# A change to a kernel

A Trainium2 kernel in raw Bass. Each change is traced through the code before it is run; then its result is given, and at the end why.

## The inputs

The reference program's inputs, by name, type and shape:

~~~text
x: float32 [64, 256, 256]
ctx_768: float32 [64, 77, 192]
L0_xattn_Wq: float32 [256, 512]
L0_xattn_Wk: float32 [192, 512]
L0_xattn_Wv: float32 [192, 512]
L0_xattn_Wo: float32 [512, 256]
L0_xattn_bo: float32 [256]
L0_ffn_sim_matrix: float32 [256, 16]
L0_ffn_gates: float32 [16]
L0_ffn_q_proj: float32 [16, 256, 64]
L0_ffn_k_proj: float32 [16, 256, 64]
L0_ffn_v_proj: float32 [16, 256, 64]
L0_ffn_o_proj: float32 [16, 64, 256]
~~~

## The kernel

This version passes the check below. Parts that the changes do not touch are left out, as marked.

~~~python
import concourse.bass as bass
from concourse import mybir
from concourse.alu_op_type import AluOpType as ALU
from contextlib import ExitStack
F32 = mybir.dt.float32
F32R = mybir.dt.float32r
U32 = mybir.dt.uint32
ACT = mybir.ActivationFunctionType
AX = mybir.AxisListType
def xattn_moe_kernel(nc, x, ctx_in, Wq, Wk, Wv, Wo, bo, sim_matrix, gates, q_proj, k_proj, v_proj, o_proj, out, rw_dram):
    B, T, C = x.shape
    NC, DC = ctx_in.shape[1:]
    P = 128
    NT = T // P
    CC = C // P
    INNER = Wq.shape[1]
    D = 64
    H = INNER // D
    HC = INNER // P
    GB = 3
    GROUPS = (B + GB - 1) // GB
    KEYS = GB * NC
    KP = KEYS + KEYS % 2
    TK = KP // 2
    HN = H * NC
    PC = (HN + P - 1) // P
    REST = HN - (PC - 1) * P
    E = sim_matrix.shape[1]
    QKV = 3 * D
    EP = E // 2
# ... lines 31 to 37 left out
    A_BANKS = 3
# ... lines 39 to 51 left out
    B_XT, B_QKV = 0, 2
    B_FILLS, B_BANKS = B_QKV + NT * EP, 3
    C_QK, C_S, C_PT, C_PV = 0, 1, 2, 3
# ... lines 55 to 65 left out
    def at(per_batch, n, which):
        return per_batch * n + which + 1
# ... lines 68 to 109 left out
    with es:
        def sb(name, shape, dt=F32):
            return es.enter_context(nc.sbuf_tensor(name, shape, dt))
        def split(name, shape):
            return sb(name + "_hi", shape, F32R), sb(name + "_lo", shape, F32R)
        def sem(name):
            return es.enter_context(nc.semaphore(name))
# ... lines 117 to 135 left out
        x2_tiles = [x2_first, *[late_tiles[:, k * NT * C:(k + 1) * NT * C].rearrange("p (t c) -> p t c", t=NT) for k in range(2)]]
# ... lines 137 to 147 left out
        both = sb("both", [P, 2, 2, KP], F32R)
        only = sb("only", [P, 2, 2, KP], F32R)
        draft = sb("draft", [P, 2, 4 * C], F32R)
        gq = sb("gq", [P, HC, CC, 2, 2 * NC], F32R)
        uo = sb("uo", [P, PC, 2, C], F32R)
        s_max = sb("s_max", [P, 2 * NT, HB])
        pT_hi = sb("pT_hi", [P, PC * T], F32R)
        pT_lo = sb("pT_lo", [P, PC * T], F32R)
        pT = [w_[:, :].rearrange("p (a b) -> p a b", a=PC) for w_ in (pT_hi, pT_lo)]
        p_sum = sb("p_sum", [P, 2, 2, NT, HB])
        x2T = split("x2T", [P, CC, T])
        rw_all = sb("rw_all", [P, EP, T])
# ... lines 160 to 174 left out
        q_rows = sb("q_rows", [P, T], F32R)
        m2 = sb("m2", [P, NT])
        p2_sum = sb("p2_sum", [P, 2, NT])
        mix = sb("mix", [P, EP, T])
        mixs = split("mixs", [P, EP, T])
        y = mix[:, EP - NT:EP, :]
        rwT = mix[0:E, 0, :]
# ... lines 182 to 191 stand in the diff
        banks_a = [es.enter_context(nc.psum_tensor(f"bank_a{k}", [P, 512], F32)) for k in range(A_BANKS)]
        banks_b = [es.enter_context(nc.psum_tensor(f"bank_b{k}", [P, 512], F32)) for k in range(B_BANKS)]
        banks_c = [es.enter_context(nc.psum_tensor(f"bank_c{k}", [P, 512], F32)) for k in range(2)]
        def bank_a(slot):
            return banks_a[A_ORDER.index(slot) % A_BANKS]
        def first_bank(kind, f):
            return banks_a[OPENING.index((kind, f)) % A_BANKS]
# ... lines 199 to 206 left out
        def bank_pt(n, k):
            return bank_a(f"PT{k}") if n else first_bank("pT", k)
        def bank_b(fill):
# ... lines 210 to 216 stand in the diff
        y_fill, y_evac = sem("y_fill"), sem("y_evac")
        ct_fill, ct_hi, ct_evac = sem("ct_fill"), sem("ct_hi"), sem("ct_evac")
        kv_fill, kv_hi, kv_evac = sem("kv_fill"), sem("kv_hi"), sem("kv_evac")
        g_fill, g_hi, g_evac = sem("g_fill"), sem("g_hi"), sem("g_evac")
        u_fill, u_hi, u_evac = sem("u_fill"), sem("u_hi"), sem("u_evac")
        g_in, u_in = sem("g_in"), sem("u_in")
        draft_out = [sem(f"draft_out{k}") for k in range(4)]
        first_out = [sem(f"first_out{k}") for k in range(FIRST_Dblock)]
        wq_fill, wq_hi = sem("wq_fill"), sem("wq_hi")
        b_fill, b_hi, b_evac = sem("b_fill"), sem("b_hi"), sem("b_evac")
        rT_fill, y2_fill, y2_evac = sem("rT_fill"), sem("y2_fill"), sem("y2_evac")
        c_fill, c_hi, c_evac = sem("c_fill"), sem("c_hi"), sem("c_evac")
        x_in, ct_in, y_out = sem("x_in"), sem("ct_in"), sem("y_out")
        ln_stats = [sem(f"ln_stats{k}") for k in (1, 2)]
        ln_var = [sem(f"ln_var{k}") for k in (1, 2)]
        ln_pow = [sem(f"ln_pow{k}") for k in (1, 2)]
        ln_done = [sem(f"ln_done{k}") for k in (1, 2)]
        rn_step = sem("rn_step")
        xb_ready = sem("xb_ready")
        s_max_ready, p_exp, p_sum_ready, p_ready = sem("s_max_ready"), sem("p_exp"), sem("p_sum_ready"), sem("p_ready")
        top_ready, idx_ready = sem("top_ready"), sem("idx_ready")
        pool_step = sem("pool_step")
        g_ready, e_ready, w_ready, w_sum_ready = sem("g_ready"), sem("e_ready"), sem("w_ready"), sem("w_sum_ready")
# ... lines 240 to 246 stand in the diff
        pad_done = sem("pad_done")
        uo_rows = [sem(f"uo_rows{k}") for k in range(HB)]
        acc_opened = sem("acc_opened")
        ln_shift = [sem(f"ln_shift{k}") for k in (1, 2)]
        passed = sem("passed")
# ... lines 252 to 257 left out
        u_dram = nc.dram_tensor("u_dram", (GROUPS, GB, HN, 2 * C), F32, kind="Internal").ap()
        def apart(eng):
            eng.sem_inc(passed, 1)
        SP_COLS = EP * T // 2
        stage = [*[mix[:, k * EP // 2:(k + 1) * EP // 2, :].rearrange("p a b -> p (a b)") for k in range(2)],
# ... lines 263 to 265 left out
        def proj_piece(ep):
            cols = slice(E + 2 * ep * QKV, E + 2 * (ep + 1) * QKV)
            loads = [(lambda s, k=k: s[:, 0:2 * QKV * CC].rearrange("p (k e x) -> p k e x", k=3, e=2)[:, k, :, :],
                      w_[2 * ep:2 * ep + 2, :, :].rearrange("e (p a) d -> p e (a d)", a=CC))
                     for k, w_ in enumerate((q_proj, k_proj, v_proj))]
# ... lines 271 to 273 left out
        def output_piece(k):
            heads = slice(k * HB, (k + 1) * HB)
            hi = wo[:, heads, :].rearrange("p a b -> p (a b)")
            return ([(lambda s, r=r: s[r * D:(r + 1) * D, 0:HB * C].rearrange("p (h c) -> p h c", h=HB),
                      Wo.rearrange("(h d) c -> d h c", h=H)[:, heads, :]) for r in range(2)],
                    [(hi, lambda s: s[:, 0:HB * C])],
                    [(hi[rows, e * C:(e + 1) * C], hi[rows, e * C:(e + 1) * C], lambda s, rows=rows, e=e: s[rows, e * C:(e + 1) * C])
                     for e in range(HB) for rows in [slice(D, P) if e % 2 == 0 else slice(0, D)]])
        def chunked_piece(dst, src, n):
            cols = n * src.shape[2]
            hi, lo = [t.rearrange("p a b -> p (a b)") for t in dst]
            return ([(lambda s: s[:, 0:cols].rearrange("p (a b) -> p a b", a=n), src)], [(hi, lambda s: s[:, 0:cols])],
                    [(lo, hi, lambda s: s[:, 0:cols])])
        def context_piece(dst, src):
            hi, lo = dst
# ... lines 289 to 313 left out
        def _(sp):
            def load_x(n):
                if n:
                    sp.wait_ge(xb_ready, at(1, n - 1, 0))
                    sp.wait_ge(ln_done[0], at(NT, n - 1, NT - 1))
                sp.dma_start(xt[:, :, :], x[n, :, :].rearrange("(t p) c -> p t c", p=P)).then_inc(x_in, 16)
            def load_ctx(gm):
                if gm:
                    sp.wait_ge(ct_fill, at(1, gm - 1, 0))
                rows = ctx_in[GB * gm:min(GB * gm + GB, B), :, :].rearrange("b k d -> (b k) d")
                for k in range(2):
                    keys = slice(k * TK, min((k + 1) * TK, rows.shape[0]))
                    count = keys.stop - keys.start
                    if count > 0:
                        sp.dma_start(ct[0:count, k, 0:DC], rows[keys, :]).then_inc(ct_in, 16)
                        sp.dma_start(ct[0:count, k, DC:2 * P], rows[keys, P:DC]).then_inc(ct_in, 16)
            def store_g(gm, f):
                sp.wait_ge(g_evac, at(H, gm, f))
# ... lines 332 to 336 left out
            def store_u(gm, f):
                hc, slot, at_k = f // 2, (H + f) % FIRST_Dblock, DRAFT[SLOT["u", f]]
                src, out_sem = (dblock[at_k], draft_out[at_k]) if gm else (first_dblock[slot], first_out[slot])
                sp.wait_ge(u_evac, at(H, gm, f))
                for b, k0, k1, row in u_rows(f):
                    if gm or b:
                        sp.dma_start(u_dram[gm, b, :, :].rearrange("(h k) x -> k h x", h=H)[k0:k1, 2 * hc:2 * hc + 2, :],
                                     src[row:row + k1 - k0, :].bitcast(F32).rearrange("p (h x) -> p h x", h=2)
                                     ).then_inc(out_sem, 16)
            def first_u(f):
                sp.wait_ge(u_evac, at(H, 0, f))
                for e, row, chunk, p0, count in first_rows(f):
                    sp.dma_start(uo[p0:p0 + count, chunk, :, :].rearrange("p l c -> p (l c)").bitcast(F32),
                                 first_dblock[(H + f) % FIRST_Dblock][row:row + count, e * 2 * C:(e + 1) * 2 * C].bitcast(F32)
                                 ).then_inc(uo_rows[f // 2], 16)
            def load_g(n):
                gm, b = n // GB, n % GB
                if gm:
                    for k in range(4):
                        if stored(k, step_of(gm, "g", H - 1), SLOT["g", H - 1], True):
                            sp.wait_ge(draft_out[k], stored(k, step_of(gm, "g", H - 1), SLOT["g", H - 1], True))
                else:
                    for k in range(FIRST_Dblock):
                        sp.wait_ge(first_out[k], first_stored(H)[k])
                sp.wait_ge(s_fill, at(2 * NT, n - 1, 3))
                sp.dma_start(gq[:, :, :, :, :].rearrange("p a b c d -> p (a b c d)").bitcast(F32), g_dram[gm, b, :, :]).then_inc(g_in, 16)
            def load_u(n):
                gm, b = n // GB, n % GB
                if gm:
                    for k in range(4):
                        sp.wait_ge(draft_out[k], stored(k, step_of(gm, "u", H - 1), SLOT["u", H - 1], True))
                else:
                    for k in range(FIRST_Dblock):
                        sp.wait_ge(first_out[k], first_stored(2 * H)[k])
                sp.wait_ge(y_fill, at(1, n - 1, 0))
                full = (PC - 1) * P
                sp.dma_start(uo[:, 0:PC - 1, :, :].rearrange("p a b c -> p a (b c)").bitcast(F32),
                             u_dram[gm, b, 0:full, :].rearrange("(a p) x -> p a x", p=P)).then_inc(u_in, 16)
# ... lines 375 to 382 stand in the diff
                    held = [p for p in range(k) if STAGE[p] == STAGE[k]]
                    if held:
                        sp.wait_ge(wt_ready, held[-1] + 1)
                    elif STAGE[k] >= 3:
                        sp.wait_ge(wq_twice, 2 * CC)
                    for view, src in PIECES[k][0]:
                        sp.dma_start(view(stage[STAGE[k]]), src).then_inc(wt_in[STAGE[k]], 16)
            load_weights(range(0, 1))
            load_x(0)
            sp.dma_start(wq_rows[:, :, :], Wq.rearrange("(a p) i -> p a i", p=P)).then_inc(wq_in, 16)
# ... lines 393 to 395 left out
            sp.dma_start(sim_raw[:, :, :], sim_matrix.rearrange("(p a) e -> p a e", a=CC)).then_inc(small_in, 16)
            sp.dma_start(sig[:, :], gates.partition_broadcast(P)).then_inc(small_in, 16)
            sp.dma_start(bo_all[:, :], bo.partition_broadcast(P)).then_inc(small_in, 16)
# ... lines 399 to 433 left out
            for kind, f in (("rows", 0), ("u", 0), ("u", 1), ("rows", 2), ("u", 2), ("u", 3), ("rows", 4), ("rows", 6), ("u", 4), ("u", 5),
                            ("u", 6), ("u", 7)):
                if kind == "rows":
# ... lines 437 to 456 left out
            load_u(2)
            load_x(3)
            turn(0, "L1")
# ... lines 460 to 466 stand in the diff
                nc.tensor.matmul(dst, lhs[1], rhs[0], start=start, stop=False)
                nc.tensor.matmul(dst, lhs[0], rhs[1], start=False, stop=False)
                return nc.tensor.matmul(dst, lhs[0], rhs[0], start=False, stop=stop)
            def part(pair, *at_):
                return [t[at_] for t in pair]
            def freed(slot, i):
                for back in range(A_BANKS, 3 * len(A_ORDER), A_BANKS):
# ... lines 474 to 478 left out
                    elif held == "Y":
                        if on(at_step + 1) and at_step >= 0:
                            return pe.wait_ge(y_evac, at(1, at_step + 1, 0))
# ... lines 482 to 490 left out
            def first_taken(kind, f):
                if kind == "xT":
                    pe.wait_ge(xt_evac, at(1, f, 0))
                elif kind == "y":
                    pe.wait_ge(y_evac, at(1, 0, 0))
                elif kind == "s":
                    pe.wait_ge(p_exp, at(2 * NT, f // (2 * NT), f % (2 * NT)))
                elif kind == "pT":
# ... lines 499 to 545 left out
            def j_k(gm, hc):
# ... lines 547 to 549 left out
                context_product(bank_job(gm, "k", hc)[:, keys], wk, slice(hc * P, (hc + 1) * P), keys).then_inc(kv_fill, 1)
            def j_v(gm, hc):
                weights(gm, W_V)
                keys = slice(0, KP)
                context_product(bank_job(gm, "v", hc)[:, keys], wv, slice(hc * P, (hc + 1) * P), keys).then_inc(kv_fill, 1)
            def j_g(gm, f):
# ... lines 556 to 559 left out
                for e in range(2):
                    dst, w_ = bank_job(gm, "g", f)[:, e * KP:e * KP + keys.stop], wq[:, 2 * hc + e, cc * P:(cc + 1) * P]
# ... lines 562 to 564 left out
            def j_u(gm, f):
# ... lines 566 to 569 left out
                for e in range(2):
                    dst, w_ = bank_job(gm, "u", f)[0:keys.stop - keys.start, e * C:(e + 1) * C], wo[:, 2 * hc + e, :]
# ... lines 572 to 574 left out
            def a_s(n, j):
                half, t = j // 2, j % 2
# ... lines 577 to 587 left out
            def a_pT(n, k):
                if k == 0:
                    pe.wait_ge(p_ready, at(2, n, 1))
                for t, chunk in ([(0, c) for c in range(PC - 1)], [(t, PC - 1) for t in range(NT)], [(1, c) for c in range(PC - 1)])[k]:
                    rows, col = (REST, t) if chunk == PC - 1 else (P, chunk)
# ... lines 593 to 595 left out
            def a_y(n, t):
# ... lines 597 to 605 left out
                for chunk in range(PC):
                    rows = slice(0, REST if chunk == PC - 1 else P)
                    last = product(bank_a("Y")[:, t * C:(t + 1) * C],
                                   [w_[rows, chunk, t * P:(t + 1) * P] for w_ in pT],
                                   [uo[rows, chunk, k, :] for k in range(2)], chunk == 0, chunk == PC - 1)
                if t == NT - 1:
                    last.then_inc(y_fill, 1)
            def query_weights():
                pe.wait_ge(wq_twice, 2 * CC)
                for k in range(HB):
                    for e in range(2):
                        for cc in range(CC):
                            last = nc.tensor.transpose((banks_b[1:3] + banks_c)[k][:, e * C + cc * P:e * C + (cc + 1) * P],
# ... lines 619 to 627 left out
            def b_qkv(n, j):
                fill, ep, t = B_QKV + j, j // NT, j % NT
                ring_b(n, fill)
                weights(n, W_QKV + ep)
                if ep == 0:
# ... lines 633 to 635 left out
                lo = 0 if ep == 0 else E + 2 * ep * QKV
                cols = slice(lo, E + 2 * (ep + 1) * QKV)
                for cc in range(CC):
                    last = product(bank_b(fill)[:, 0:cols.stop - lo], part(x2T, slice(None), cc, slice(t * P, (t + 1) * P)),
                                   part(wqkv, slice(None), cc, cols), cc == 0, cc == CC - 1)
# ... lines 641 to 647 stand in the diff
                last.then_inc(c_fill, 1)
            def c_s(n):
                pe.wait_ge(rwT_ready, at(1, n, 0))
# ... lines 651 to 658 stand in the diff
                pe.wait_ge(p2_ready, at(NT, n, NT - 1))
                for k in range(3):
                    last = nc.tensor.transpose(bank_c(C_PT)[:, k * P:(k + 1) * P], p2[:, k * P:(k + 1) * P], ident[:, :])
                last.then_inc(c_fill, 1)
            def c_rT(n):
# ... lines 664 to 667 left out
                for t in range(NT):
                    last = nc.tensor.transpose(bank_rT[0:E, t * P:(t + 1) * P], rw[:, t, :], ident[:, :])
                last.then_inc(rT_fill, 1)
            def c_pv(n):
# ... lines 672 to 692 stand in the diff
                for cc in range(CC):
                    last = nc.tensor.matmul(bank_b(0)[:, 0:E], ones[:, :], sim_sq[:, cc, :], start=cc == 0, stop=cc == CC - 1)
                last.then_inc(sim_norm, 1)
            pe.wait_ge(consts, 4)
            for k, (kind, f) in enumerate(OPENING):
# ... lines 698 to 717 left out
                elif kind == "pT":
# ... lines 719 to 736 left out
            def step(i):
                nxt, ahead, now, before, earlier = i + 2, i + 1, i, i - 1, i - 2
                def do(n, fn, *k):
                    if on(n):
                        fn(n, *k)
                def fill(slot, n, fn, *k):
                    if on(n):
                        freed(slot, i)
                        fn(n, *k)
                do(before, b_qkv, 6)
# ... lines 747 to 765 stand in the diff
                fill("PT1", ahead, a_pT, 1)
                do(before, b_qkv, 13)
                fill("PT2", ahead, a_pT, 2)
# ... lines 769 to 771 left out
                do(now, b_xT, 0)
                do(now, b_xT, 1)
                turn(i, "M1")
# ... lines 775 to 785 stand in the diff
                turn(i, "L1")
                do(now, b_qkv, 3)
                do(before, c_pv)
# ... lines 789 to 826 left out
        def _(act):
            copy = ACT.Copy
# ... lines 829 to 838 left out
            def a_xT(n):
                act.wait_ge(xt_fill, at(1, n, 0))
                nc.scalar.activation(xT[0][:, :, :].rearrange("p a b -> p (a b)"), bank_xt(n)[:, :], copy).then_inc(xt_hi, 1)
            keys = slice(0, KEYS)
            def j_ct(gm):
# ... lines 844 to 849 left out
                nc.scalar.activation(cT[1][D:P, 1, keys], src[D:P, 1, keys], copy).then_inc(ct_hi, 1)
            def stacks(src, k, cols):
# ... lines 852 to 854 left out
                nc.scalar.activation(both[0:D, k, 1, cols], src[D:P, cols], copy).then_inc(kv_hi, 1)
# ... lines 856 to 871 left out
            def draft_free(gm, kind, f):
# ... lines 873 to 881 left out
                if at_k >= 2 and on(i - 2):
                    act.wait_ge(y2_fill, at(1, i - 2, 0))
                return dblock[at_k]
            def j_g(gm, f):
# ... lines 886 to 892 left out
                nc.scalar.activation(dst[:, 0], src.rearrange("p h (b k) -> p h b k", b=GB), copy).then_inc(g_hi, 1)
            def first_g(f):
# ... lines 895 to 900 left out
                nc.scalar.activation(dst[:, 0, :, 1:GB], src[:, :, NC:KEYS].rearrange("p h (b k) -> p h b k", b=GB - 1), copy).then_inc(g_hi, 1)
            def j_u(gm, f):
# ... lines 903 to 912 left out
                nc.scalar.activation(dst[:, 0], bank_job(gm, "u", f)[0:TK, :].rearrange("p (h c) -> p h c", h=2), copy).then_inc(u_hi, 1)
            def a_exp(n, j):
                half, t = j // 2, j % 2
# ... lines 916 to 921 left out
            def a_pT(n, k):
                act.wait_ge(pt_fill, at(3, n, k))
                if k == 1:
                    nc.scalar.activation(pT[0][0:REST, PC - 1, :], bank_pt(n, 1)[0:REST, 0:T], copy).then_inc(pt_hi, 1)
                else:
                    t = k // 2
                    nc.scalar.activation(pT[0][:, 0:PC - 1, t * P:(t + 1) * P],
                                         bank_pt(n, k)[:, :].rearrange("p (a b) -> p a b", a=PC - 1), copy).then_inc(pt_hi, 1)
            def b_xT(n, t):
                act.wait_ge(b_fill, b_at(n, B_XT + t))
                nc.scalar.activation(x2T[0][:, :, t * P:(t + 1) * P], bank_b(B_XT + t)[:, 0:CC * P].rearrange("p (a b) -> p a b", a=CC),
                                     copy).then_inc(b_hi, 1)
# ... lines 934 to 936 left out
            def b_first(n, t):
# ... lines 938 to 943 left out
                for e in range(2):
                    last = nc.scalar.activation(acc[:, t, e, :], bank_b(B_QKV + t)[:, E + e * QKV:E + (e + 1) * QKV], copy,
# ... lines 946 to 957 left out
            def ln2_b(n):
# ... lines 959 to 962 left out
                if n > 1:
                    act.wait_ge(mix_lo, at(4, n - 2, 1))
                ln_b(1, n, x2_tiles[n % 3], x2n)
            def c_part(n, fill, dst, src):
                act.wait_ge(c_fill, c_at(n, fill))
                nc.scalar.activation(dst, src, copy).then_inc(c_hi, 1)
            def c_qk(n):
# ... lines 970 to 978 stand in the diff
                    act.wait_ge(c_evac, c_read(n, C_S) - NT + 1 + t)
# ... lines 980 to 989 stand in the diff
                    act.wait_ge(mix_lo, at(4, n - 1, 0))
                nc.scalar.activation(rwT[:, :], bank_rT[0:E, 0:T], copy).then_inc(rwT_ready, 1)
                act.wait_ge(rwT_ready, at(1, n, 0))
                nc.scalar.dma_start(rw_dram[:, :], rwT[:, :]).then_inc(rwT_out, 16)
            def c_rw(n):
                act.wait_ge(rwT_out, 16 * (n + 1))
                if n:
                    act.wait_ge(mix_ready, at(4, n - 1, 3))
                else:
                    act.wait_ge(wt_ready, len(PIECES))
                for k in range(2):
                    nc.scalar.dma_start(rw_all[k * D:(k + 1) * D, :, :],
                                        rw_dram[:, :].rearrange("(a k) t -> k a t", k=2)[k].partition_broadcast(D)).then_inc(rw_all_in, 16)
            def c_pv(n):
# ... lines 1004 to 1009 stand in the diff
                if kind == "ct":
                    j_ct(f)
                    if f == 0:
# ... lines 1013 to 1028 left out
                elif kind == "pT":
# ... lines 1030 to 1050 left out
            def step(i):
                nxt, ahead, now, before, earlier = i + 2, i + 1, i, i - 1, i - 2
                def do(n, fn, *k):
                    if on(n):
                        fn(n, *k)
# ... lines 1056 to 1126 left out
        def _(dve):
# ... lines 1128 to 1168 left out
            def ln2_a(n):
                dve.wait_ge(y_evac, at(1, n, 0))
# ... lines 1171 to 1181 left out
            def flat(pair, *at_):
                return [t[at_].rearrange("p a b -> p (a b)") for t in pair]
            def a_xT(n):
                hi, lo = flat(xT, slice(None), slice(None), slice(None))
                dve.wait_ge(xt_hi, at(1, n, 0))
                V.tensor_tensor(lo, bank_xt(n)[:, :], hi.bitcast(F32), ALU.subtract).then_inc(xt_evac, 1)
# ... lines 1188 to 1205 left out
            def first_g(f):
                src = bank_job(0, "g", f)[:, 0:2 * KP].rearrange("p (h x) -> p h x", h=2)
                hi, lo = [gq[:, f // 2, f % 2, k, :].rearrange("p (h k) -> p h k", h=2) for k in range(2)]
                V.tensor_tensor(lo, src[:, :, 0:NC], hi.bitcast(F32), ALU.subtract)
                dst = first_dblock[f % FIRST_Dblock][:, 0:GB * 4 * NC].rearrange("p (b l h k) -> p l h b k", b=GB, l=2, h=2)
                V.tensor_tensor(dst[:, 1, :, 1:GB], src[:, :, NC:KEYS].rearrange("p h (b k) -> p h b k", b=GB - 1),
                                dst[:, 0, :, 1:GB].bitcast(F32), ALU.subtract).then_inc(g_evac, 1)
            def j_g(gm, f):
# ... lines 1214 to 1219 left out
                V.tensor_tensor(dst[:, 1], src.rearrange("p h (b k) -> p h b k", b=GB), dst[:, 0].bitcast(F32),
                                ALU.subtract).then_inc(g_evac, 1)
            def j_u(gm, f):
                dve.wait_ge(u_hi, at(H, gm, f))
                dst = (dblock[DRAFT[SLOT["u", f]]] if gm else first_dblock[(H + f) % FIRST_Dblock])[0:TK, :].rearrange("p (h l c) -> p l h c", h=2, l=2)
                V.tensor_tensor(dst[:, 1], bank_job(gm, "u", f)[0:TK, :].rearrange("p (h c) -> p h c", h=2), dst[:, 0].bitcast(F32),
                                ALU.subtract).then_inc(u_evac, 1)
# ... lines 1227 to 1230 left out
            def a_psum(n, half):
                dve.wait_ge(p_exp, at(2 * NT, n, 2 * half + 1))
                if n:
                    dve.wait_ge(p_ready, at(2, n - 1, half))
                V.reciprocal(p_sum[:, half, 1, :, :], p_sum[:, half, 0, :, :]).then_inc(p_sum_ready, 1)
            def a_pT(n, k):
                dve.wait_ge(pt_hi, at(3, n, k))
                if k == 1:
                    V.tensor_tensor(pT[1][0:REST, PC - 1, :], bank_pt(n, 1)[0:REST, 0:T], pT[0][0:REST, PC - 1, :].bitcast(F32),
                                    ALU.subtract).then_inc(pt_evac, 1)
                else:
                    cols = slice(k // 2 * P, (k // 2 + 1) * P)
                    V.tensor_tensor(pT[1][:, 0:PC - 1, cols], bank_pt(n, k)[:, :].rearrange("p (a b) -> p a b", a=PC - 1),
                                    pT[0][:, 0:PC - 1, cols].bitcast(F32), ALU.subtract).then_inc(pt_evac, 1)
            def a_y(n):
                dve.wait_ge(y_fill, at(1, n, 0))
                dve.wait_ge(xb_ready, at(1, n, 0))
                V.tensor_tensor(x2_tiles[n % 3][:, :, :].rearrange("p a b -> p (a b)"), bank_a("Y")[:, :],
                                xb[:, :, :].rearrange("p a b -> p (a b)"), ALU.add).then_inc(y_evac, 1)
            def b_xT(n, t):
                dve.wait_ge(b_hi, at(NT, n, t))
                V.tensor_tensor(x2T[1][:, :, t * P:(t + 1) * P], bank_b(B_XT + t)[:, 0:CC * P].rearrange("p (a b) -> p a b", a=CC),
                                x2T[0].bitcast(F32)[:, :, t * P:(t + 1) * P], ALU.subtract).then_inc(b_evac, 1)
            def b_z(n, t):
# ... lines 1255 to 1257 left out
                V.scalar_tensor_tensor(z[:, t, :], bank_b(B_QKV + t)[:, 0:E], rn[:, 2, t:t + 1], sig[:, :],
                                       ALU.mult, ALU.subtract).then_inc(top_ready, 1)
# ... lines 1260 to 1271 left out
            def b_wsum(n):
                dve.wait_ge(w_ready, at(1, n, 0))
                V.tensor_reduce(w_sum[:, 0, :], w[:, :, :], AX.X, ALU.add).then_inc(w_sum_ready, 1)
                dve.wait_ge(w_sum_ready, at(2, n, 0))
                V.reciprocal(w_sum[:, 1, :], w_sum[:, 0, :]).then_inc(w_sum_ready, 1)
            def b_qkv(n, j):
                fill, ep, t = B_QKV + j, j // NT, j % NT
                dve.wait_ge(b_fill, b_at(n, fill))
                for k in range(2):
                    e = 2 * ep + k
                    src = bank_b(fill)[:, k * QKV:(k + 1) * QKV]
                    if ep == 1:
# ... lines 1284 to 1286 left out
                    V.scalar_tensor_tensor(acc[:, t, k, :], src, rw[:, t, e:e + 1], acc[:, t, k, :],
                                           ALU.mult, ALU.add).then_inc(b_evac, 1)
            def c_part(n, fill, which, pair, src):
                dve.wait_ge(c_hi, at(2, n, which))
# ... lines 1291 to 1297 stand in the diff
                dve.wait_ge(c_fill, c_at(n, C_S))
                apart(dve)
                for t in range(NT):
                    keys = slice(t * P, t * P + (t + 1) * P)
                    V.tensor_tensor_reduce(out=p2[:, keys], in0=bank_c(C_S)[:, keys], in1=causal[:, T - (t + 1) * P:T],
# ... lines 1303 to 1309 stand in the diff
                dve.wait_ge(p2_sum_ready, at(1, n, 0))
                for t in range(NT):
                    keys = slice(t * P, t * P + (t + 1) * P)
                    V.tensor_scalar(p2[:, keys], p2[:, keys], p2_sum[:, 1, t:t + 1], None, ALU.mult).then_inc(p2_ready, 1)
            def c_mix(n, j):
# ... lines 1315 to 1327 stand in the diff
                    if kind == "ct":
                        j_ct(gm)
                    elif kind == "k":
# ... lines 1331 to 1337 left out
            def step(i):
                nxt, ahead, now, before, earlier = i + 2, i + 1, i, i - 1, i - 2
                def do(n, fn, *k):
                    if on(n):
                        fn(n, *k)
# ... lines 1343 to 1355 left out
                do(nxt, ln1_a)
                do(now, b_norm, 1)
                do(ahead, a_psum, 1)
# ... lines 1359 to 1365 stand in the diff
                do(ahead, a_pT, 1)
                do(before, b_qkv, 13)
                do(ahead, a_pT, 2)
# ... lines 1369 to 1376 left out
                do(before, c_qk)
                do(now, b_z, 1)
                do(now, b_top)
# ... lines 1380 to 1385 stand in the diff
                turn(i, "M3")
                do(before, c_pT)
                do(now, b_qkv, 2)
                do(now, b_qkv, 3)
                do(before, c_mix, 0)
                do(before, c_mix, 1)
# ... lines 1392 to 1398 stand in the diff
                dve.wait_ge(small_in, 48)
                V.tensor_tensor(sim_sq[:, :, :], sim_raw[:, :, :], sim_raw[:, :, :], ALU.mult).then_inc(sim_step, 1)
            def sim_sums():
                dve.wait_ge(sim_norm, 1)
                V.tensor_copy(sim_n[:, :], bank_b(0)[:, 0:E]).then_inc(sim_norm, 1)
            def sim_gates():
# ... lines 1405 to 1414 left out
                V.tensor_tensor(wsim[1][:, :, :], sim_sq[:, :, :], wsim[0].bitcast(F32)[:, :, :], ALU.subtract).then_inc(sim_step, 1)
                dve.wait_ge(sig_step, 1)
                V.tensor_scalar(half_e[:, :], half_e[:, :], 1.0, None, ALU.add).then_inc(sig_step, 1)
# ... lines 1418 to 1503 left out
        def _(pool):
            G = nc.gpsimd
            CHAIN = 9
            G.memset(ident[:, :], 0.0).then_inc(pool_step, 1)
            G.memset(causal[:, :], 0.0).then_inc(pool_step, 1)
            G.iota(iota_i[:, :], pattern=[[1, E]], base=0, channel_multiplier=0).then_inc(pool_step, 1)
# ... lines 1510 to 1512 left out
            G.affine_select(out=causal[:, :], in_=causal[:, :], compare_op=ALU.is_ge, fill=MASKED, base=P,
                            pattern=[[-1, T]], channel_multiplier=1).then_inc(pool_step, 1)
            G.tensor_copy(iota[:, :], iota_i[:, :]).then_inc(pool_step, 1)
# ... lines 1516 to 1525 left out
            def power(n, k):
# ... lines 1527 to 1534 left out
                G.tensor_tensor(dst, src, expo[:, 0:m], ALU.pow).then_inc(ln_pow[k], 1)
                pool.wait_ge(ln_pow[k], at(1, n, 0))
                G.tensor_tensor(shift[k][:, :], minus[k][:, :], pow_out[k][:, 0, :], ALU.mult).then_inc(ln_shift[k], 1)
            def a_xb(n):
# ... lines 1539 to 1541 left out
                else:
                    pool.wait_ge(y_evac, at(1, n - 1, 0))
                G.tensor_tensor(xb[:, :, :], xt[:, :, :], bo_all[:, :].unsqueeze(1).to_broadcast([P, NT, C]),
                                ALU.add).then_inc(xb_ready, 1)
            def b_route_1(n):
                pool.wait_ge(top_ready, at(4, n, 3))
                apart(pool)
                G.tensor_scalar(z_top[:, :], top[:, :, 0], 0.0, None, ALU.max).then_inc(pool_step, 1)
                G.tensor_scalar(g[:, :, :], z[:, :, :], 0.0, None, ALU.max).then_inc(pool_step, 1)
                G.tensor_scalar(busy[:, :], top[:, :, 0], 0.0, 2.0 * E, ALU.is_gt, ALU.mult).then_inc(pool_step, 1)
                G.tensor_scalar(act_on[:, :, :], z[:, :, :], 0.0, None, ALU.is_gt).then_inc(pool_step, 1)
                pool.wait_ge(pool_step, chain(n, 1))
                G.tensor_tensor(g[:, :, :], g[:, :, :], z_top[:, :].unsqueeze(2).to_broadcast([P, NT, E]),
                                ALU.subtract).then_inc(g_ready, 1)
                pool.wait_ge(pool_step, chain(n, 2))
                G.tensor_tensor(wanted[:, :, :], iota[:, :].unsqueeze(1).to_broadcast([P, NT, E]),
                                busy[:, :].unsqueeze(2).to_broadcast([P, NT, E]), ALU.subtract).then_inc(pool_step, 1)
            def b_route_2(n):
                pool.wait_ge(idx_ready, at(3, n, 2))
                pool.wait_ge(pool_step, chain(n, 4))
                G.tensor_tensor(off[:, :, :, :], wanted[:, :, :].unsqueeze(2).to_broadcast([P, NT, 2, E]),
                                idxf[:, :, 0:2].unsqueeze(3).to_broadcast([P, NT, 2, E]), ALU.subtract).then_inc(pool_step, 1)
                pool.wait_ge(pool_step, chain(n, 5))
                G.tensor_scalar(picks[:, :, :, :], off[:, :, :, :], 0.0, None, ALU.is_equal).then_inc(pool_step, 1)
                for k in range(2):
                    pool.wait_ge(pool_step, chain(n, 6 + k))
                    G.tensor_tensor(act_on[:, :, :], act_on[:, :, :], picks[:, :, k, :], ALU.add).then_inc(pool_step, 1)
            def b_w(n):
                pool.wait_ge(pool_step, chain(n, 8))
                pool.wait_ge(e_ready, at(1, n, 0))
                G.tensor_tensor(w[:, :, :], w[:, :, :], act_on[:, :, :], ALU.mult).then_inc(w_ready, 1)
            def b_rw(n):
# ... lines 1574 to 1576 left out
                G.tensor_tensor(rw[:, :, :], w[:, :, :], w_sum[:, 1, :].unsqueeze(2).to_broadcast([P, NT, E]),
                                ALU.mult).then_inc(rw_ready, 1)
            def b_sum(n, t):
                pool.wait_ge(b_evac, b_read(n, B_QKV + NT * (EP - 1) + t))
                if n:
                    pool.wait_ge(v2_ready, at(2, n - 1, 1))
                    pool.wait_ge(c_fill, c_at(n - 1, C_QK))
                pool.wait_ge(rwT_out, 16 * (n + 1))
# ... lines 1585 to 1597 stand in the diff
                G.tensor_tensor(part, part, p_sum[:, half, 1, :, :].unsqueeze(3).to_broadcast([P, NT, HB, NC]),
                                ALU.mult).then_inc(p_ready, 1)
            def c_mix(n, j):
                if j == 2:
                    pool.wait_ge(draft_out[3], stored(3, n + 1, "E3", True))
                pool.wait_ge(mix_hi, at(4, n, j))
                G.tensor_tensor(mixs[1][:, 2 * j:2 * j + 2, :], mix[:, 2 * j:2 * j + 2, :],
                                mixs[0].bitcast(F32)[:, 2 * j:2 * j + 2, :], ALU.subtract).then_inc(mix_lo, 1)
            def step(i):
                nxt, ahead, now, before, earlier = i + 2, i + 1, i, i - 1, i - 2
# ... lines 1608 to 1614 stand in the diff
                do(ahead, a_p, 1)
                do(nxt, power, 0)
                do(before, b_sum, 0)
                do(before, b_sum, 1)
# ... lines 1619 to 1627 left out
            G.tensor_tensor(sim_n[:, :], sim_n[:, :], expo[:, NT:NT + 1].to_broadcast([P, E]), ALU.pow).then_inc(sim_norm, 1)
# ... lines 1629 to 1641 left out
            for i in range(1, B + 2):
# ... lines 1643 to 1663 left out
~~~

## The check

Each version is built for the chip and then run in the instruction-level simulator with its race detector on. The run must end, and the outputs must be finite and agree with the reference within bounds. A version can fail by a data race, a semaphore race, a deadlock, NaN or inf, wrong values, a read of memory that it has not written, or a refusal by the build. The simulator fills memory that was never written with NaN and refuses most reads of bytes that still belong to an earlier tile.

## Change 1, to the kernel above

~~~diff
--- before.py
+++ after.py
@@ -182,10 +182,11 @@
         qkv = mix[:, 0:2, :].rearrange("p a b -> p (a b)")[:, 0:NT * QKV].rearrange("p (t f) -> p t f", t=NT)
         x2n = mix[:, 2:2 + NT, :]
         p2 = mix[:, 4:6, :].rearrange("p a b -> p (a b)")[:, 0:3 * P]
-        k_hi, q_stack, k_stack = [mixs[0][:, k, :] for k in range(3)]
-        v2 = [mixs[0][:, 4 + k, :].rearrange("p (t a d) -> p t a d", t=NT, a=2) for k in range(2)]
-        p2T = [mixs[1][:, 2 * k:2 * k + 2, :].rearrange("p a b -> p (a b)")[:, 0:3 * P].rearrange("p (a b) -> p a b", a=3)
-               for k in range(2)]
+        k_hi, q_stack, k_stack = [(*[mixs[0][:, k, :]] * (B - 1), pT[0][:, k, :]) for k in range(3)]
+        v2 = [[rows.rearrange("p (t a d) -> p t a d", t=NT, a=2) for rows in (*[mixs[0][:, 4 + k, :]] * (B - 1), pT[1][:, k, :])]
+              for k in range(2)]
+        p2T = [[rows.rearrange("p a b -> p (a b)")[:, 0:3 * P].rearrange("p (a b) -> p a b", a=3)
+                for rows in (*[mixs[1][:, 2 * k:2 * k + 2, :]] * (B - 1), pT[k][:, 3 - k:5 - k, :])] for k in range(2)]
         first_dblock = [draft[:, 0, :], draft[:, 1, :], *[mixs[k][:, j * EP // 2:(j + 1) * EP // 2, :].rearrange("p a b -> p (a b)")
                                                           for k in range(2) for j in range(2)]]
         dblock = [first_dblock[k] for k in FIRST_USE]
@@ -210,7 +211,13 @@
             return banks_b[fill % B_BANKS]
         def bank_c(fill):
             return banks_c[{C_QK: 1, C_S: 0, C_PT: 1, C_PV: 0}[fill]]
-        bank_rT, bank_y2 = banks_c[0], banks_c[1]
+        bank_rT = banks_c[0]
+        def bank_y2(n, t):
+            if n == B - 1:
+                return (banks_c[1], banks_a[1])[t][:, 0:C]
+            return (banks_a[0] if n == B - 2 else banks_c[1])[:, t * C:(t + 1) * C]
+        def y_tile(n):
+            return x2_tiles[n % 3] if n == B - 2 else y
         xt_fill, xt_hi, xt_evac = sem("xt_fill"), sem("xt_hi"), sem("xt_evac")
         s_fill = sem("s_fill")
         pt_fill, pt_hi, pt_evac = sem("pt_fill"), sem("pt_hi"), sem("pt_evac")
@@ -240,7 +247,7 @@
         rw_ready, qkv_ready, v2_ready = sem("rw_ready"), sem("qkv_ready"), sem("v2_ready")
         rwT_ready, rwT_out, rw_all_in, aT2_ready = sem("rwT_ready"), sem("rwT_out"), sem("rw_all_in"), sem("aT2_ready")
         p2_exp, p2_sum_ready, p2_ready = sem("p2_exp"), sem("p2_sum_ready"), sem("p2_ready")
-        mix_ready, mix_hi, mix_lo = sem("mix_ready"), sem("mix_hi"), sem("mix_lo")
+        mix_ready, mix_hi, mix_lo, last_lo = sem("mix_ready"), sem("mix_hi"), sem("mix_lo"), sem("last_lo")
         wq_in, wq_twice = sem("wq_in"), sem("wq_twice")
         consts, wt_in, wt_hi, wt_ready = sem("consts"), [sem(f"wt_in{k}") for k in range(5)], sem("wt_hi"), sem("wt_ready")
         small_in, sig_step, sim_step, sim_norm = sem("small_in"), sem("sig_step"), sem("sim_step"), sem("sim_norm")
@@ -375,8 +382,13 @@
                 sp.dma_start(uo[0:REST, PC - 1, :, :].rearrange("p b c -> p (b c)").bitcast(F32),
                              u_dram[gm, b, full:HN, :]).then_inc(u_in, 16)
             def store(n):
-                sp.wait_ge(y2_evac, at(1, n, 0))
-                sp.dma_start(out[n, :, :].rearrange("(t p) c -> p t c", p=P), y[:, :, :]).then_inc(y_out, 16)
+                if n < B - 1:
+                    sp.wait_ge(y2_evac, at(1, n, 0))
+                    sp.dma_start(out[n, :, :].rearrange("(t p) c -> p t c", p=P), y_tile(n)[:, :, :]).then_inc(y_out, 16)
+                    return
+                for t in range(NT):
+                    sp.wait_ge(y2_evac, at(1, n, t))
+                    sp.dma_start(out[n, t * P:(t + 1) * P, :], y[:, t, :]).then_inc(y_out, 16)
             load_ctx(0)
             def load_weights(pieces):
                 for k in pieces:
@@ -460,7 +472,7 @@
             turn(0, "L2")
             for i in range(1, B + 2):
                 step(i)
-            sp.wait_ge(y_out, 16 * B)
+            sp.wait_ge(y_out, 16 * (B - 1 + NT))
         @block.tensor
         def _(pe):
             def product(dst, lhs, rhs, start=True, stop=True):
@@ -641,7 +653,7 @@
                 last.then_inc(b_fill, 1)
             def c_qk(n):
                 if n:
-                    pe.wait_ge(y2_evac, at(1, n - 1, 0))
+                    pe.wait_ge(y2_evac, at(1, n - 1 if n < B - 1 else n - 2, 0))
                 pe.wait_ge(qkv_ready, at(NT, n, NT - 1))
                 for t in range(NT):
                     last = nc.tensor.transpose(bank_c(C_QK)[:, t * P:(t + 1) * P], qkv[:, t, 0:2 * D], ident[:, :])
@@ -651,8 +663,8 @@
                 pe.wait_ge(c_evac, c_read(n, C_QK))
                 for t in range(NT):
                     keys, dst = (t + 1) * P, bank_c(C_S)[:, t * P:t * P + (t + 1) * P]
-                    nc.tensor.matmul(dst, q_stack[:, t * P:(t + 1) * P], k_stack[:, 0:keys], start=True, stop=False)
-                    last = nc.tensor.matmul(dst, q_rows[:, t * P:(t + 1) * P], k_stack[:, 0:keys], start=False, stop=True)
+                    nc.tensor.matmul(dst, q_stack[n][:, t * P:(t + 1) * P], k_stack[n][:, 0:keys], start=True, stop=False)
+                    last = nc.tensor.matmul(dst, q_rows[:, t * P:(t + 1) * P], k_stack[n][:, 0:keys], start=False, stop=True)
                 last.then_inc(c_fill, 1)
             def c_pT(n):
                 pe.wait_ge(c_evac, c_read(n, C_QK))
@@ -672,21 +684,26 @@
                 pe.wait_ge(c_evac, c_read(n, C_S))
                 pe.wait_ge(c_evac, c_read(n, C_PT))
                 pe.wait_ge(v2_ready, at(2, n, 1))
-                vs = [[w_[:, t, :, :].rearrange("p a b -> p (a b)") for w_ in v2] for t in range(NT)]
-                product(bank_c(C_PV)[:, 0:T], vs[0], [w_[:, 0:2, :].rearrange("p a b -> p (a b)") for w_ in p2T], True, False)
-                product(bank_c(C_PV)[:, P:T], vs[1], part(p2T, slice(None), 2, slice(None)), False, True).then_inc(c_fill, 1)
+                vs = [[w_[n][:, t, :, :].rearrange("p a b -> p (a b)") for w_ in v2] for t in range(NT)]
+                product(bank_c(C_PV)[:, 0:T], vs[0], [w_[n][:, 0:2, :].rearrange("p a b -> p (a b)") for w_ in p2T], True, False)
+                product(bank_c(C_PV)[:, P:T], vs[1], [w_[n][:, 2, :] for w_ in p2T], False, True).then_inc(c_fill, 1)
             def c_y(n, quarter):
                 t, half = quarter // 2, quarter % 2
                 if quarter == 0:
                     pe.wait_ge(c_evac, c_read(n, C_PT))
+                    if n == B - 2:
+                        pe.wait_ge(y_evac, at(1, B - 1, 0))
                     weights(n, W_O2)
                 for ep in range(half * EP // 2, (half + 1) * EP // 2):
                     if t == 0 and ep % 2 == 0:
-                        pe.wait_ge(mix_lo, at(4, n, ep // 2))
-                    last = product(bank_y2[:, t * C:(t + 1) * C],
+                        if n < B - 1:
+                            pe.wait_ge(mix_lo, at(4, n, ep // 2))
+                        else:
+                            pe.wait_ge((mix_lo, last_lo)[ep // 2 % 2], ep // 4 + 1 + (4 * n if ep // 2 % 2 == 0 else 0))
+                    last = product(bank_y2(n, t),
                                    part(mixs, slice(None), ep, slice(t * P, (t + 1) * P)),
                                    part(wo2, slice(None), ep, slice(None)), ep == 0, ep == EP - 1)
-                if quarter == 3:
+                if quarter == 3 or n == B - 1 and half == 1:
                     last.then_inc(y2_fill, 1)
             def sim_norms():
                 pe.wait_ge(sim_step, 1)
@@ -747,19 +764,23 @@
                 turn(i, "E0")
                 do(before, c_rT)
                 do(before, b_qkv, 7)
-                do(earlier, c_y, 0)
+                if i != B:
+                    do(earlier, c_y, 0)
                 fill("S0", ahead, a_s, 0)
                 do(before, b_qkv, 8)
                 fill("S1", ahead, a_s, 1)
-                do(earlier, c_y, 1)
+                if i != B:
+                    do(earlier, c_y, 1)
                 do(before, b_qkv, 9)
                 fill("S2", ahead, a_s, 2)
                 do(before, b_qkv, 10)
                 fill("S3", ahead, a_s, 3)
-                do(earlier, c_y, 2)
+                if i != B:
+                    do(earlier, c_y, 2)
                 do(before, b_qkv, 11)
                 turn(i, "E1")
-                do(earlier, c_y, 3)
+                if i != B:
+                    do(earlier, c_y, 3)
                 turn(i, "E2")
                 do(before, b_qkv, 12)
                 fill("PT0", ahead, a_pT, 0)
@@ -775,11 +796,17 @@
                 fill("XT", nxt, a_xT)
                 turn(i, "M2")
                 do(before, c_qk)
+                if i == B:
+                    c_y(B - 2, 0)
+                    c_y(B - 2, 1)
                 do(now, b_qkv, 0)
                 do(now, b_qkv, 1)
                 turn(i, "M3")
                 do(now, b_qkv, 2)
                 do(before, c_s)
+                if i == B:
+                    c_y(B - 2, 2)
+                    c_y(B - 2, 3)
                 fill("Y", ahead, a_y, 0)
                 do(ahead, a_y, 1)
                 do(before, c_pT)
@@ -970,9 +997,9 @@
                 src = bank_c(C_QK)[:, 0:T]
                 act.wait_ge(c_fill, c_at(n, C_QK))
                 nc.scalar.activation(q_rows[0:D, :], src[0:D, :], copy)
-                nc.scalar.activation(k_hi[D:P, :], src[D:P, :], copy)
-                nc.scalar.activation(q_stack[D:P, :], src[0:D, :], copy)
-                nc.scalar.activation(k_stack[0:D, :], src[D:P, :], copy).then_inc(c_hi, 1)
+                nc.scalar.activation(k_hi[n][D:P, :], src[D:P, :], copy)
+                nc.scalar.activation(q_stack[n][D:P, :], src[0:D, :], copy)
+                nc.scalar.activation(k_stack[n][0:D, :], src[D:P, :], copy).then_inc(c_hi, 1)
             def c_exp(n):
                 for t in range(NT):
                     keys = slice(t * P, t * P + (t + 1) * P)
@@ -980,10 +1007,10 @@
                     nc.scalar.activation(p2[:, keys], p2[:, keys], ACT.Exp, bias=m2[:, t:t + 1], scale=-1.0,
                                          accum_out=p2_sum[:, 0, t:t + 1]).then_inc(p2_exp, 1)
             def c_pT(n):
-                if n:
+                if 0 < n < B - 1:
                     act.wait_ge(y2_fill, at(1, n - 1, 0))
                 act.wait_ge(draft_out[2], stored(2, n + 1, "E2", True))
-                c_part(n, C_PT, p2T[0][:, :, :].rearrange("p a b -> p (a b)"), bank_c(C_PT)[:, 0:3 * P])
+                c_part(n, C_PT, p2T[0][n][:, :, :].rearrange("p a b -> p (a b)"), bank_c(C_PT)[:, 0:3 * P])
             def c_rT(n):
                 act.wait_ge(rT_fill, at(1, n, 0))
                 if n:
@@ -1004,6 +1031,8 @@
                 act.wait_ge(c_fill, c_at(n, C_PV))
                 nc.scalar.activation(aT2[:, :], bank_c(C_PV)[:, 0:T], copy).then_inc(aT2_ready, 1)
             def c_mix(n, j):
+                if n == B - 1 and j == 0:
+                    act.wait_ge(y2_fill, at(1, n - 1, 0))
                 act.wait_ge(mix_ready, at(4, n, j))
                 nc.scalar.activation(mixs[0][:, 2 * j:2 * j + 2, :], mix[:, 2 * j:2 * j + 2, :], copy).then_inc(mix_hi, 1)
             for kind, f in OPENING:
@@ -1291,7 +1320,7 @@
                 V.tensor_tensor(pair[1], src, pair[0].bitcast(F32), ALU.subtract).then_inc(c_evac, 1)
             def c_qk(n):
                 dve.wait_ge(c_hi, at(2, n, 0))
-                for stack, hi, rows in ((q_stack, q_rows, slice(0, D)), (k_stack, k_hi, slice(D, P))):
+                for stack, hi, rows in ((q_stack[n], q_rows, slice(0, D)), (k_stack[n], k_hi[n], slice(D, P))):
                     last = V.tensor_tensor(stack[rows, :], bank_c(C_QK)[rows, 0:T], hi.bitcast(F32)[rows, :], ALU.subtract)
                 last.then_inc(c_evac, 1)
             def c_s(n):
@@ -1303,7 +1332,7 @@
                                            scale=-SCALE, scalar=BIG, op0=ALU.add, op1=ALU.min,
                                            accum_out=m2[:, t:t + 1]).then_inc(c_evac, 1)
             def c_pT(n):
-                c_part(n, C_PT, 1, flat(p2T, slice(None), slice(None), slice(None)), bank_c(C_PT)[:, 0:3 * P])
+                c_part(n, C_PT, 1, [w_[n][:, :, :].rearrange("p a b -> p (a b)") for w_ in p2T], bank_c(C_PT)[:, 0:3 * P])
             def c_p(n):
                 dve.wait_ge(p2_exp, at(NT, n, NT - 1))
                 V.reciprocal(p2_sum[:, 1, :], p2_sum[:, 0, :]).then_inc(p2_sum_ready, 1)
@@ -1315,13 +1344,22 @@
                 dve.wait_ge(rw_all_in, 32 * (n + 1))
                 dve.wait_ge(aT2_ready, at(1, n, 0))
                 if j == 3 and n:
-                    dve.wait_ge(y_out, 16 * n)
+                    dve.wait_ge(y_out, 16 * (n if n < B - 1 else n - 1))
                 V.tensor_tensor(mix[:, 2 * j:2 * j + 2, :], rw_all[:, 2 * j:2 * j + 2, :],
                                 aT2[:, :].unsqueeze(1).to_broadcast([P, 2, T]), ALU.mult).then_inc(mix_ready, 1)
             def c_y(n):
-                dve.wait_ge(y2_fill, at(1, n, 0))
-                V.tensor_tensor(y[:, :, :].rearrange("p a b -> p (a b)"), bank_y2[:, :],
-                                x2_tiles[n % 3][:, :, :].rearrange("p a b -> p (a b)"), ALU.add).then_inc(y2_evac, 1)
+                if n < B - 1:
+                    dve.wait_ge(y2_fill, at(1, n, 0))
+                    V.tensor_tensor(y_tile(n)[:, :, :].rearrange("p a b -> p (a b)"), (banks_a[0] if n == B - 2 else banks_c[1])[:, :],
+                                    x2_tiles[n % 3][:, :, :].rearrange("p a b -> p (a b)"), ALU.add).then_inc(y2_evac, 1)
+                    return
+                for t in range(NT):
+                    dve.wait_ge(y2_fill, at(1, n, t))
+                    V.tensor_tensor(y[:, t, :], bank_y2(n, t), x2_tiles[n % 3][:, t, :], ALU.add).then_inc(y2_evac, 1)
+            def last_mix_lo(j):
+                dve.wait_ge(mix_hi, at(4, B - 1, j))
+                V.tensor_tensor(mixs[1][:, 2 * j:2 * j + 2, :], mix[:, 2 * j:2 * j + 2, :],
+                                mixs[0].bitcast(F32)[:, 2 * j:2 * j + 2, :], ALU.subtract).then_inc(last_lo, 1)
             def turn(i, slot):
                 if job(i, slot):
                     gm, kind, f = job(i, slot)
@@ -1359,7 +1397,8 @@
                 do(now, b_norm, 2)
                 do(before, b_qkv, 11)
                 turn(i, "E1")
-                do(earlier, c_y)
+                if i != B:
+                    do(earlier, c_y)
                 do(before, b_qkv, 12)
                 turn(i, "E2")
                 do(ahead, a_pT, 0)
@@ -1380,6 +1419,8 @@
                 do(now, b_index)
                 do(before, c_s)
                 do(before, c_p)
+                if i == B:
+                    c_y(B - 2)
                 do(now, b_wsum)
                 turn(i, "M2")
                 do(ahead, a_y)
@@ -1392,7 +1433,11 @@
                 turn(i, "L1")
                 do(now, b_qkv, 4)
                 do(before, c_mix, 2)
+                if i == B:
+                    last_mix_lo(1)
                 do(before, c_mix, 3)
+                if i == B:
+                    last_mix_lo(3)
                 do(now, b_qkv, 5)
                 turn(i, "L2")
             def sim_squares():
@@ -1585,13 +1630,15 @@
                 G.tensor_tensor(qkv[:, t, :], acc[:, t, 0, :], acc[:, t, 1, :], ALU.add).then_inc(qkv_ready, 1)
             def c_v(n):
                 pool.wait_ge(qkv_ready, at(NT, n, NT - 1))
-                if n:
+                if n == B - 1:
+                    pool.wait_ge(y_fill, at(1, n, 0))
+                elif n:
                     pool.wait_ge(y2_fill, at(1, n - 1, 0))
                 apart(pool)
                 v_in = qkv[:, :, 2 * D:QKV].unsqueeze(2).to_broadcast([P, NT, 2, D])
-                G.tensor_copy(v2[0][:, :, :, :], v_in).then_inc(v2_ready, 1)
+                G.tensor_copy(v2[0][n][:, :, :, :], v_in).then_inc(v2_ready, 1)
                 pool.wait_ge(v2_ready, at(2, n, 0))
-                G.tensor_tensor(v2[1][:, :, :, :], v_in, v2[0].bitcast(F32)[:, :, :, :], ALU.subtract).then_inc(v2_ready, 1)
+                G.tensor_tensor(v2[1][n][:, :, :, :], v_in, v2[0][n].bitcast(F32)[:, :, :, :], ALU.subtract).then_inc(v2_ready, 1)
             def a_p(n, half):
                 pool.wait_ge(p_sum_ready, at(2, n, half))
                 part = probs[:, :, half * HB * NC:(half + 1) * HB * NC].rearrange("p t (h k) -> p t h k", h=HB)
@@ -1608,7 +1655,7 @@
                 def do(n, fn, *k):
                     if on(n):
                         fn(n, *k)
-                for j in range(4):
+                for j in range(0, 4, 2 if earlier == B - 1 else 1):
                     do(earlier, c_mix, j)
                 do(now, power, 1)
                 do(ahead, a_p, 0)
~~~

### Trace

1. Hunks in order.
- Views: `k_hi, q_stack, k_stack, v2, p2T` become B-entry tuples; entry B-1 lies in `pT[0]`/`pT[1]` instead of `mixs`.
- Banks: `bank_y2(n, t)` uses `banks_a[0]` for B-2, `banks_c[1]`/`banks_a[1]` for B-1, else `banks_c[1]`; `y_tile(B-2)` is an x2 tile.
- A new semaphore `last_lo`.
- SP: `store` splits for B-1; the final wait is 16*(B-1+NT).
- PE: `c_qk` wait, `c_s`/`c_pv` operands, `c_y` waits, bank and increments, and the place of `c_y(B-2)`.
- ACT: `c_qk` targets, `c_pT` wait, `c_mix` wait.
- DVE: `c_qk`, `c_pT`, `c_mix` wait, `c_y`, `last_mix_lo`, ordering.
- Pool: `c_v` wait and targets, stride 2 in the last `c_mix`.

2. Shapes. `bank_pt(n, k)[:, :].rearrange("p (a b) -> p a b", a=PC - 1)` puts 512 columns into pieces of P=128, so PC=5; two row tiles make T=256. `pT[0]` holds 5 chunks of 256: k_hi at 0, q_stack 1, k_stack 2, p2T[0] at 3:5. `pT[1]`: v2 at 0 and 1, p2T[1] at 2:4. Nothing overlaps. p2T needs 384 of 512 columns, v2 2*2*64=256. All are F32R, as the `mixs` operands were. `pT` is defined above the line that uses it.

3. Could a stale or unwritten byte of `pT` be read? `q_stack[B-1]` gets rows D:P from ACT and 0:D from DVE; `k_stack` the reverse, with `k_hi` read only on D:P, where ACT wrote it. All 256 columns are written. p2T gets all 384 columns and v2 both halves. Rows past REST of chunk 4 are overwritten, in the columns that p2T uses, before `c_pv`. Covered.

4. Is `pT` still in use by `a_y(B-1)`? That runs at i=B-2; `c_qk(B-1)` at i=B. ACT waits `c_fill` for C_QK, posted by a PE transpose after the `a_y` matmuls, and the Trainium skill's TensorE page says MATMULs start and complete in program order. DVE's `a_pT` reads came before `pt_evac`, hence before `a_y`. DVE's writes follow `c_hi`. Pool writes v2 after `pool.wait_ge(y_fill, at(1, n, 0))`, value B, which is the last `y_fill` increment. The dropped `y2_fill` wait guarded `mixs` rows 4 and 5, no longer the target.

5. Bank `banks_c[1]`, with `c_qk(B-1)` now ahead of `c_y(B-2)`. The wait `at(1, n - 2, 0)` is y2_evac >= B-2, the evacuation of B-3, its last y2 user. Who ensures that C_PT(B-2) was read out, now that the wait in `c_y(B-2, 0)` comes later? `c_pv(B-2)` at i=B-1 holds `pe.wait_ge(c_evac, c_read(n, C_PT))`, earlier on PE. That order holds.

6. Bank `banks_a[0]` for B-2. At i=B-1 and B, `ahead` is B or B+1 and `nxt` is past B, so S, PT, XT and Y fills are off; Y(B-1) at i=B-2 is the last of them. PE waits y_evac >= B; DVE's `a_y(B-1)` follows its `a_pT`, which follows ACT's copies and, through `p_ready`, the exponentials. The job table is left out; jobs build groups that attention at i=B-2 already consumed. For B-1, `banks_a[1]` is covered by that same wait and `banks_c[1]` by `c_read(n, C_PT)`. DVE reads `banks_c[1]` while PE fills `banks_a[1]`: different banks. In B-2 both halves share a bank, but t=0 is complete before t=1's start clears the bits, and DVE waits for quarter 3.

7. Counts. y2_fill and y2_evac rise once per n up to B-2, giving B-1; then B and B+1 for the two halves, matching `at(1, B-1, t)`. Fill increments at quarters 1 and 3. y_out: B-1 whole stores plus 2, total 16*(B+1), equal to the final wait. `mix_lo` for B-1: Pool j=0,2 gives 4n+1 and 4n+2; PE at ep=0 wants 4n+1, at ep=4 wants 4n+2. `last_lo`: ep=2 wants 1, ep=6 wants 2; DVE posts after j=1, then j=3. Printed `mix_lo` waits elsewhere refer to n-1 or n-2, unaffected.

8. Can `dve.wait_ge(y_out, 16 * (n - 1))` at n=B-1 be met by mixed completions, since store(B-2) may be in flight? The DMA page of the Trainium skill warns of two DMAs sharing a semaphore. But `c_mix(B-2, 3)` already waited 16*(B-2) on DVE at i=B-1, before `c_y(B-2)` allowed that store. So stores up to B-3 had fully landed, and the B-1 wait is already met. Store(B-2) reads an x2 tile, not `mix[6:8]`, so `c_mix(B-1, 3)` does not overwrite its source.

9. The in-place x2 sum: output and one input have identical addresses element by element, the other input is PSUM. Tile (B-2)%3 would next belong to batch B+1, which does not exist. LN2's readers of B-2 precede its routing and projection by dependency.

10. `mixs` between B-2 and B-1. `c_y(B-2)` reads it at i=B, while c_qk, c_v and c_pT of B-1 write `pT`. The first `mixs` write of B-1 is ACT's `c_mix(B-1, 0)`, behind `y2_fill` >= B-1, after quarter 3. Pool's and DVE's lo writes follow `mix_hi`, so they inherit it. `last_mix_lo(3)` lacks Pool's `draft_out[3]` wait; Pool's `c_mix(B-2, 2)` waited for the stored count through step B-1, ahead of PE's read of that region, so it is ordered unless a job sits in step B.

11. `mix` reuse: DVE `c_s(B-1)` writes p2 in `mix[4:6]`, which Pool reads for B-2. PE issues `c_y(B-2, 0)` and `(1)` before `c_s`; together they wait for all four `mix_lo` values, and DVE waits `c_fill` of C_S. Closed by that placement. The last y writes `mix[6:8]` after y2_fill, hence after `last_lo` 2.

12. Deadlock at i=B. PE: c_qk, c_y 0-1 (Pool's mix_lo at the start of its step), c_s (DVE c_qk), c_y 2-3, c_pT. DVE: c_s, c_p, c_y(B-2), then c_pT and c_mix. PE's c_y 2-3 needs nothing from DVE's c_y. `last_mix_lo(1)` waits for ACT `c_mix(B-1, 1)`, needing mix_ready 2 and y2_fill, both earlier. ACT's exact step order is left out; no printed dependency goes back. At i=B+1 Pool supplies j=0,2 and PE completes.

13. Riskiest access: `c_qk(B-1)` into `banks_c[1]` before `c_y(B-2)`; `c_pv(B-2)`'s wait on C_PT closes it. Next is the y_out wait, closed by the wait at B-2. No fault found; the forecast is a pass, with the unseen ACT order and job table as the remaining risk.

Verdict before the run: it passes the check (chance of passing: 87 in 100).

### Result

The version passed the check.

## Why change 1 passed

A near version failed with a data race:

~~~text
PsumBankConflict: PSUM bank conflict (core 0): DVE READ(bank_c1) and the earlier PE WRITE(bank_c1) both use PSUM bank 7, partitions 0-31, and nothing orders them: the earlier instruction is PE instruction #17300 and engine DVE is only synchronized with PE instructions through #17282.
Prior Instruction I-24127 :  PE Matmult out=[dt.float32@bank_c1_set+256:[[512, 128], [1, 256]]] in=[dt.float32r@wo2_hi_set+1280:[[2048, 128], [1, 256]], dt.float32r@mixs_hi_set+1408:[[2048, 128], [1, 128]]] start_tensor_calc=False stop_tensor_calc=False tile_size=(128, 128) tile_position=(0, 0) 
[cut]
~~~

From that version to this one:

~~~diff
--- before.py
+++ after.py
@@ -213,6 +213,8 @@
             return banks_c[{C_QK: 1, C_S: 0, C_PT: 1, C_PV: 0}[fill]]
         bank_rT = banks_c[0]
-        def bank_y2(n):
-            return banks_a[0] if n == B - 2 else banks_c[1]
+        def bank_y2(n, t):
+            if n == B - 1:
+                return (banks_c[1], banks_a[1])[t][:, 0:C]
+            return (banks_a[0] if n == B - 2 else banks_c[1])[:, t * C:(t + 1) * C]
         def y_tile(n):
             return x2_tiles[n % 3] if n == B - 2 else y
@@ -699,5 +701,5 @@
                         else:
                             pe.wait_ge((mix_lo, last_lo)[ep // 2 % 2], ep // 4 + 1 + (4 * n if ep // 2 % 2 == 0 else 0))
-                    last = product(bank_y2(n)[:, t * C:(t + 1) * C],
+                    last = product(bank_y2(n, t),
                                    part(mixs, slice(None), ep, slice(t * P, (t + 1) * P)),
                                    part(wo2, slice(None), ep, slice(None)), ep == 0, ep == EP - 1)
@@ -1349,10 +1351,10 @@
                 if n < B - 1:
                     dve.wait_ge(y2_fill, at(1, n, 0))
-                    V.tensor_tensor(y_tile(n)[:, :, :].rearrange("p a b -> p (a b)"), bank_y2(n)[:, :],
+                    V.tensor_tensor(y_tile(n)[:, :, :].rearrange("p a b -> p (a b)"), (banks_a[0] if n == B - 2 else banks_c[1])[:, :],
                                     x2_tiles[n % 3][:, :, :].rearrange("p a b -> p (a b)"), ALU.add).then_inc(y2_evac, 1)
                     return
                 for t in range(NT):
                     dve.wait_ge(y2_fill, at(1, n, t))
-                    V.tensor_tensor(y[:, t, :], bank_y2(n)[:, t * C:(t + 1) * C], x2_tiles[n % 3][:, t, :], ALU.add).then_inc(y2_evac, 1)
+                    V.tensor_tensor(y[:, t, :], bank_y2(n, t), x2_tiles[n % 3][:, t, :], ALU.add).then_inc(y2_evac, 1)
             def last_mix_lo(j):
                 dve.wait_ge(mix_hi, at(4, B - 1, j))
~~~

The place most easily broken is the last batch's output sum, which the change splits into two halves. DVE adds half t=0 after `dve.wait_ge(y2_fill, at(1, n, t))`, that is after the first half's increment, while PE goes on with half t=1. `return (banks_c[1], banks_a[1])[t][:, 0:C]` puts the halves in different PSUM banks, so DVE's read and PE's writes never share one.

In the near version `bank_y2(n)` gave `banks_c[1]` for both halves of B-1, at columns `t * C:(t + 1) * C`. Its message names a DVE read of bank_c1 and the PE matmul into `bank_c1_set+256`, which is the t=1 half, with operands `wo2_hi` and `mixs_hi`; DVE was synchronised with PE only through #17282 and the matmul is #17300. The columns are disjoint, but the bank and partitions 0-31 are the same.

The deciding rule is in the message (same bank, same partitions, nothing orders them) and in the Trainium skill's PSUM page, which guards by bank × quadrant, not by address. Batches before B-1 keep both halves in one bank safely, because DVE waits for an increment posted only at `quarter == 3`.

`banks_a[1]` is free by then: PE waited `y_evac` for B-1 before `c_y(B-2)`.

On a chip. No chip run of this version is shown, and a pass in the simulator leaves that open.

The trace in hindsight. Step 6 decided it: "DVE reads `banks_c[1]` while PE fills `banks_a[1]`: different banks", the very point on which the near version failed.



The counts in step 7 recompute: y_out reaches 16*(B-1+2) = 16*(B+1), and y2_evac reaches B and B+1 for the last halves.

Steps 6, 10 and 12 rest partly on left-out lines: the job table behind `banks_a`, the step B jobs in "unless a job sits in step B", and ACT's step order. The pass settles these doubts for the simulator's schedule and race detector.

To carry over. When a result is split so that one engine drains the first half while TensorE still writes the second, check that the halves lie in different PSUM banks, since disjoint columns of one bank × quadrant still collide.
